# BitNet weight quantisation: ternary rounding moved from the scalar engine to the vector engine through an int8 scratch tile laid over the routing buffers

A Trainium2 kernel in raw Bass, reviewed for correctness before it was run.

## The reference

~~~python
import numpy as np
import jax
import jax.numpy as jnp
def _softmax(x, axis=-1):
    return jax.nn.softmax(x, axis=axis)
def _gelu(x):
    return jax.nn.gelu(x, approximate=True)
def _silu(x):
    return jax.nn.silu(x)
def _sigmoid(x):
    return jax.nn.sigmoid(x)
def _layernorm(x, axis=-1, eps=1e-05):
    m = jnp.mean(x, axis=axis, keepdims=True)
    v = jnp.var(x, axis=axis, keepdims=True)
    return (x - m) / jnp.sqrt(v + eps)
def _scatter_add(tgt, idx, src, axis=0):
    return tgt.at[idx].add(src)
def _segment_sum(src, seg, n):
    return jax.ops.segment_sum(src, seg, n)
kernel_name = 'mk_flamingo_gated_d1_seqx_r4_d77ec5'
def setup_inputs(seed: int=0):
    np.random.seed(seed)
    _w = jnp.asarray
    def _rec_inputs():
        import jax
        import jax.numpy as jnp
        _rk = jax.random.key(seed)
        x = -0.000125 + 0.9999 * jax.random.normal(jax.random.fold_in(_rk, 1), (4, 512, 512), jnp.float32)
        _lenS = 512 - jax.random.randint(jax.random.fold_in(_rk, 7), (4,), 0, max(1, 512 // 4) + 1, jnp.int32)
        _lenS2 = 512 - jax.random.randint(jax.random.fold_in(_rk, 8), (4,), 0, max(1, 512 // 4) + 1, jnp.int32)
        itok_BxS_13_99985 = jax.random.randint(jax.random.fold_in(_rk, 11), (4, 512), 13, 99986, jnp.int32)
        _ctx_2048P = jax.random.normal(jax.random.fold_in(_rk, 12), (4, 16, 512), jnp.float32)
        _ctx_2048c = jax.random.dirichlet(jax.random.fold_in(_rk, 512), 0.3 * jnp.ones((16,), jnp.float32), (4, 512))
        _ctx_2048t = jnp.einsum('bsk,bkd->bsd', _ctx_2048c, _ctx_2048P)
        _ctx_2048t = _ctx_2048t * jax.lax.rsqrt(jnp.mean(jnp.square(_ctx_2048t)) + 1e-12) * 0.953939
        ctx_2048 = 6.82029e-06 + 0.0200006 * (_ctx_2048t + 0.3 * jax.random.normal(jax.random.fold_in(_rk, 612), (4, 512, 512), jnp.float32))
        _g = jax.random.normal(jax.random.fold_in(_rk, 9001), (2, 1), jnp.float32)
        _g = jnp.sign(_g) * jnp.maximum(jnp.abs(_g), 1.0) + (_g == 0) * 1.0
        g_xattn = _g[0]
        g_ffn = _g[1]
        return (x, itok_BxS_13_99985, ctx_2048, g_xattn, g_ffn)
    x, itok_BxS_13_99985, ctx_2048, g_xattn, g_ffn = _rec_inputs()
    def _L0_xattn_setup():
        import jax, jax.numpy as jnp
        import numpy as np
        B, S, D = (4, 1024, 512)
        E = 4
        F = 2048 // E
        VOCAB = 25000
        key = jax.random.key(seed)
        k1, k2, k3, k4, k5 = jax.random.split(key, 5)
        hidden_states = jax.random.normal(k1, (B, S, D), dtype=jnp.float32)
        token_ids = jax.random.randint(k2, (B, S), 0, VOCAB, dtype=jnp.int64)
        Wg = jax.random.normal(k3, (E, F, D), dtype=jnp.float32) * 0.02
        Wu = jax.random.normal(k4, (E, F, D), dtype=jnp.float32) * 0.02
        Wd = jax.random.normal(k5, (E, D, F), dtype=jnp.float32) * 0.02
        return {'hidden_states': hidden_states, 'token_ids': token_ids, 'Wg': Wg, 'Wu': Wu, 'Wd': Wd}
    _L0_xattn_all = _L0_xattn_setup()
    _L0_xattn_in = {k: v for k, v in _L0_xattn_all.items() if k in ()}
    del _L0_xattn_all
    def _L0_ffn_setup():
        import jax, jax.numpy as jnp
        import numpy as np
        ACT_BITS = 8
        EPS = 1e-05
        def act_quant(x, bits=ACT_BITS):
            qb = float(2 ** (bits - 1))
            scale = qb / jnp.clip(jnp.max(jnp.abs(x), axis=-1, keepdims=True), EPS)
            xq = jnp.clip(jnp.round(x * scale), -qb, qb - 1) / scale
            return x + jax.lax.stop_gradient(xq - x)
        def weight_quant(w):
            scale = 1.0 / jnp.clip(jnp.mean(jnp.abs(w)), EPS)
            wq = jnp.clip(jnp.round(w * scale), -1.0, 1.0) / scale
            return w + jax.lax.stop_gradient(wq - w)
        def fwht(x):
            shape = x.shape
            n = shape[-1]
            x = x.reshape(-1, n)
            h = 1
            while h < n:
                x = x.reshape(-1, n // (2 * h), 2, h)
                a, b = (x[..., 0, :], x[..., 1, :])
                x = jnp.stack([a + b, a - b], axis=-2).reshape(-1, n)
                h *= 2
            return (x * (1.0 / np.sqrt(n)).astype(np.float32)).reshape(shape)
        def bitlinear(x, w):
            return jnp.einsum('bsh,oh->bso', act_quant(x), weight_quant(w))
        def h_bitlinear(x, w):
            return jnp.einsum('bsh,oh->bso', act_quant(fwht(x)), weight_quant(w))
        key = jax.random.key(seed)
        k1, k2, k3, k4 = jax.random.split(key, 4)
        H, I = (512, 2048)
        B, S = (4, 512)
        std_in = 1.0 / np.sqrt(H)
        std_mid = 1.0 / np.sqrt(I)
        return {'x': jax.random.normal(k1, (B, S, H), dtype=jnp.float32), 'w_gate': jax.random.normal(k2, (I, H), dtype=jnp.float32) * std_in, 'w_up': jax.random.normal(k3, (I, H), dtype=jnp.float32) * std_in, 'w_down': jax.random.normal(k4, (H, I), dtype=jnp.float32) * std_mid}
    _L0_ffn_all = _L0_ffn_setup()
    _L0_ffn_in = {k: v for k, v in _L0_ffn_all.items() if k in ('w_gate', 'w_up', 'w_down')}
    del _L0_ffn_all
    return {'x': x, 'itok_BxS_13_99985': itok_BxS_13_99985, 'ctx_2048': ctx_2048, 'g_xattn': g_xattn, 'g_ffn': g_ffn, 'L0_ffn_w_gate': _L0_ffn_in['w_gate'], 'L0_ffn_w_up': _L0_ffn_in['w_up'], 'L0_ffn_w_down': _L0_ffn_in['w_down']}
def reference(x, itok_BxS_13_99985, ctx_2048, g_xattn, g_ffn, L0_ffn_w_gate, L0_ffn_w_up, L0_ffn_w_down):
    import jax
    import jax.numpy as jnp
    def _L0_xattn_ref(hidden_states, token_ids, Wg, Wu, Wd):
        import jax, jax.numpy as jnp
        import numpy as np
        B, S, D = (4, 1024, 512)
        E = 4
        F = 2048 // E
        VOCAB = 25000
        tokens_per_expert = VOCAB // E
        tid = jnp.clip(token_ids, 0, VOCAB - 1)
        expert_ids = jnp.minimum(tid // tokens_per_expert, E - 1)
        out = jnp.zeros_like(hidden_states)
        for e in range(E):
            g = jax.nn.silu(jnp.einsum('bsd,fd->bsf', hidden_states, Wg[e]))
            u = jnp.einsum('bsd,fd->bsf', hidden_states, Wu[e])
            y = jnp.einsum('bsf,df->bsd', g * u, Wd[e])
            out = jnp.where((expert_ids == e)[..., None], y, out)
        return out
    def _L0_ffn_ref(x, w_gate, w_up, w_down):
        import jax, jax.numpy as jnp
        import numpy as np
        ACT_BITS = 8
        EPS = 1e-05
        def act_quant(x, bits=ACT_BITS):
            qb = float(2 ** (bits - 1))
            scale = qb / jnp.clip(jnp.max(jnp.abs(x), axis=-1, keepdims=True), EPS)
            xq = jnp.clip(jnp.round(x * scale), -qb, qb - 1) / scale
            return x + jax.lax.stop_gradient(xq - x)
        def weight_quant(w):
            scale = 1.0 / jnp.clip(jnp.mean(jnp.abs(w)), EPS)
            wq = jnp.clip(jnp.round(w * scale), -1.0, 1.0) / scale
            return w + jax.lax.stop_gradient(wq - w)
        def fwht(x):
            shape = x.shape
            n = shape[-1]
            x = x.reshape(-1, n)
            h = 1
            while h < n:
                x = x.reshape(-1, n // (2 * h), 2, h)
                a, b = (x[..., 0, :], x[..., 1, :])
                x = jnp.stack([a + b, a - b], axis=-2).reshape(-1, n)
                h *= 2
            return (x * (1.0 / np.sqrt(n)).astype(np.float32)).reshape(shape)
        def bitlinear(x, w):
            return jnp.einsum('bsh,oh->bso', act_quant(x), weight_quant(w))
        def h_bitlinear(x, w):
            return jnp.einsum('bsh,oh->bso', act_quant(fwht(x)), weight_quant(w))
        gate = bitlinear(x, w_gate)
        up = bitlinear(x, w_up)
        intermediate = jax.nn.silu(gate) * up
        return h_bitlinear(intermediate, w_down)
    x = x + jnp.tanh(g_xattn[0]) * _L0_xattn_ref(_layernorm(x, axis=-1), itok_BxS_13_99985, ctx_2048, ctx_2048, ctx_2048)
    x = x + jnp.tanh(g_ffn[0]) * _L0_ffn_ref(_layernorm(x, axis=-1), L0_ffn_w_gate, L0_ffn_w_up, L0_ffn_w_down)
    return x
_drawn_inputs = setup_inputs
def setup_inputs(seed=0):
    import zlib
    import numpy as np
    out = dict(_drawn_inputs(seed))
    spreads = {}
    factors = {}
    for name, (base, spread) in spreads.items():
        noise = np.random.default_rng([zlib.crc32(name.encode()), seed]).standard_normal(out[name].shape)
        drawn = base * np.exp(spread * noise) if base else spread * noise
        out[name] = jnp.asarray(drawn.astype(out[name].dtype))
    for name, factor in factors.items():
        out[name] = (out[name] * factor).astype(out[name].dtype)
    return out
~~~

## The kernel before

This version passed the check below.

Parts that the change does not touch are left out, as marked.

~~~python
from contextlib import ExitStack
import concourse.bass as bass
from concourse import mybir
F32 = mybir.dt.float32
F32R = mybir.dt.float32r
BF16 = mybir.dt.bfloat16
I32 = mybir.dt.int32
ALU = mybir.AluOpType
ACT = mybir.ActivationFunctionType
AX_X = mybir.AxisListType.X
P = 128
T = 2048
D = 512
F = 2048
E = 4
NT = T // P
DC = D // P
FC = F // P
NQ = F // 512
VOCAB = 25000
PER_EXPERT = VOCAB // E
NI = NT + E - 1
N_LEAD = NT - 3
LN_EPS = 1e-5
Q_EPS = 1e-5
QB = 128.0
MAGIC = 12582912.0
HAD_SCALE = float(F) ** -0.5
C_ID, C_H, C_TRI, C_ONE, C_IOTA = 0, P, 2 * P, 3 * P, 4 * P
C_TOK, C_ROW = 5 * P, 5 * P + NT
C_PART, C_N = 5 * P + 2 * NT, 5 * P + 2 * NT + 4
def ds(i, n=1):
    return bass.ds(i, n)
class Steps:
    def __init__(self, eng, sem, base=0):
        self.eng, self.sem, self.base, self.n = eng, sem, base, 0
    def did(self, ins):
        ins.then_inc(self.sem, 1)
        self.n += 1
        return self.n
    def wait(self, number=None):
        self.eng.wait_ge(self.sem, self.base + (self.n if number is None else number))
def gated_moe_bitnet_kernel(nc, x, ids, ctxt, wgate, wup, wdown, gates, consts, out):
    with ExitStack() as persistent:
        def sb(name, shape, dt, stack=persistent):
            return stack.enter_context(nc.sbuf_tensor(name, shape, dt))
        def sem(name):
            return persistent.enter_context(nc.semaphore(name))
# ... lines 49 to 52 left out
        xs = sb("xs", [P, NT, D], F32)
        wq = sb("wq", [P, 3, DC * F], BF16)
        order = sb("order", [P, NT], I32)
        gate_in = sb("gate_in", [P, 2], F32)
        tanh_g = sb("tanh_g", [P, 2], F32)
        wabs = sb("wabs", [P, 4], F32)
        wsum = sb("wsum", [P, 3], F32)
        wmean = sb("wmean", [P, 3], F32)
        wscale = sb("wscale", [P, 3], F32)
        gate_c = sb("gate_c", [P, 1], F32)
        up_c = sb("up_c", [P, 1], F32)
# ... lines 64 to 77 left out
        xq = sb("xq", [P, 2, D], BF16)
        xmax = sb("xmax", [P, 2], F32)
        xamax = sb("xamax", [P, 2], F32)
        xrec = sb("xrec", [P, 2], F32)
        xqs = sb("xqs", [P, 2], F32)
        gate_s = sb("gate_s", [P, 2], F32)
        up_s = sb("up_s", [P, NT], F32)
        early = ExitStack()
        stage = sb("stage", [P, 4, 4 * D], F32, early)
        ct_hi = sb("ct_hi", [P, E * DC, D], F32R, early)
        ct_lo = sb("ct_lo", [P, E * DC, D], F32R, early)
        scratch = sb("scratch", [P, 4, D], F32, early)
        pick_row = scratch[:, 0:2, :].bitcast(BF16).rearrange("p a (t r) -> p (a t) r", r=P)
        pick_tile = scratch[:, 2, 0:NT * NT].rearrange("p (t a) -> p t a", a=NT)
        xn = scratch[:, 0:2, :]
        sil = scratch[:, 2, :]
        act = scratch[:, 3, :]
        xT_hi = sb("xT_hi", [P, D], F32R, early)
        xT_lo = sb("xT_lo", [P, D], F32R, early)
        aT_hi = sb("aT_hi", [P, D], F32R, early)
        aT_lo = sb("aT_lo", [P, D], F32R, early)
        idt = sb("idt", [P, NT], I32, early)
        member = sb("member", [P, E, NT], F32, early)
        total = sb("total", [P, E * NT], F32, early)
        incl = sb("incl", [P, E * NT], F32, early)
        excl = sb("excl", [P, E * NT], F32, early)
        place = sb("place", [P, E, NT], F32, early)
        pos = sb("pos", [P, NT], F32, early)
        pos_i = sb("pos_i", [P, NT], I32, early)
        hi_i = sb("hi_i", [P, NT], I32, early)
        lo_i = sb("lo_i", [P, NT], I32, early)
        hi_f = sb("hi_f", [P, NT], F32, early)
        lo_f = sb("lo_f", [P, NT], BF16, early)
        iota_bf = sb("iota_bf", [P, P], BF16, early)
        pick_part = sb("pick_part", [P, NT, 2, NT], BF16, early)
        order_part = sb("order_part", [P, 2, NT], F32, early)
        start = sb("start", [P, E + 1], F32, early)
        start_i = sb("start_i", [P, E], I32, early)
        cut_i = sb("cut_i", [P, E], I32, early)
        cut = sb("cut", [P, E], F32, early)
        cut_row = sb("cut_row", [P, E], F32, early)
        cut_place = sb("cut_place", [P, E], F32, early)
        tile_e = sb("tile_e", [P, NT], F32, early)
        place_e = sb("place_e", [P, NT], F32, early)
        base_mask = sb("base_mask", [P, NT], F32, early)
        cut_mask = sb("cut_mask", [P, 3, 4], F32, early)
        weight = sb("weight", [P, NI], F32, early)
        tile_tab = sb("tile_tab", [P, NI], I32, early)
        exp_tab = sb("exp_tab", [P, NI], I32, early)
        early.close()
        late = ExitStack()
        xqT = sb("xqT", [P, 2, DC, P], BF16, late)
        sg = sb("sg", [P, 2, 512], F32, late)
        prod = sb("prod", [P, 2, FC, P], F32, late)
        bfly = sb("bfly", [P, FC, P], F32, late)
        mixed = sb("mixed", [P, 2, FC, P], F32, late)
        mT = sb("mT", [P, 2, 4, P], F32, late)
        y = sb("y", [P, 2, F], F32, late)
        yq = sb("yq", [P, 2, F], BF16, late)
        yqT = sb("yqT", [P, 2, 4, P], BF16, late)
        ymax_part = sb("ymax_part", [P, 2, 3], F32, late)
        ymax = sb("ymax", [P, 2], F32, late)
        yamax = sb("yamax", [P, 2], F32, late)
        yrec = sb("yrec", [P, 2], F32, late)
        yqs = sb("yqs", [P, 2], F32, late)
        yqs_minus = sb("yqs_minus", [P, 2], F32, late)
        out_s = sb("out_s", [P, NT], F32, late)
        res = sb("res", [P, 2, D], F32, late)
        late.close()
        bank = [persistent.enter_context(nc.psum_tensor(f"bank{b}", [P, 512], F32)) for b in range(8)]
        ps_xT, ps_h, ps_aT, ps_y, ps_rank, ps_order, ps_wsum = (bank[b] for b in (0, 1, 2, 3, 4, 5, 6))
        ps_y_last = bank[4]
        ps_gate, ps_up, ps_mT, ps_had, ps_yT, ps_down, ps_xqT = bank[0], (bank[1], bank[2]), *bank[3:8]
        yT_bf, xqT_bf = (b_[:, 0:D // 2].bitcast(BF16).rearrange("p (b m) -> p b m", m=P) for b_ in (ps_yT, ps_xqT))
        end_mT, end_had, end_yT, end_down = (ps_mT, ps_gate), (ps_had, ps_up[0]), (yT_bf, xqT_bf), (ps_down, ps_up[1])
        in_ids, in_small = sem("in_ids"), sem("in_small")
        in_slot = [sem(f"in_slot{c}") for c in range(4)]
        gathered = [sem(f"gathered{t}") for t in range(7)]
        dve_step, pool_step, act_step = sem("dve_step"), sem("pool_step"), sem("act_step")
        member_set, rank_done, picks_set, order_done, order_set = map(
            sem, ("member_set", "rank_done", "picks_set", "order_done", "order_set"))
        tables_set, tanh_done, id_bf_set = sem("tables_set"), sem("tanh_done"), sem("id_bf_set")
        ct_hi_set, ct_lo_set = sem("ct_hi_set"), sem("ct_lo_set")
        stats_set, rstd_set, xn_set = sem("stats_set"), sem("rstd_set"), sem("xn_set")
        xT_done, xT_hi_set, xT_lo_set = sem("xT_done"), sem("xT_hi_set"), sem("xT_lo_set")
        h_done, sil_set, act_set = sem("h_done"), sem("sil_set"), sem("act_set")
        aT_done, aT_hi_set, aT_lo_set = sem("aT_done"), sem("aT_hi_set"), sem("aT_lo_set")
        y_done, item_done = sem("y_done"), sem("item_done")
        wabs_set, wsum_done = sem("wabs_set"), sem("wsum_done")
        wclip_set, wq_set = sem("wclip_set"), sem("wq_set")
        fstats_set, frstd_set, xq_set = sem("fstats_set"), sem("frstd_set"), sem("xq_set")
        xamax_set, factors_set, xn2_set, xqs_set, xround_set = map(
            sem, ("xamax_set", "factors_set", "xn2_set", "xqs_set", "xround_set"))
        factor_c_set = sem("factor_c_set")
        pick_tile_set, row_picks_set = sem("pick_tile_set"), sem("row_picks_set")
        top_set, xrec_set, yamax_set, yrec_set = map(sem, ("top_set", "xrec_set", "yamax_set", "yrec_set"))
        xqT_done, xqT_set = sem("xqT_done"), sem("xqT_set")
        gate_done, up_done, sg_set, prod_set = sem("gate_done"), sem("up_done"), sem("sg_set"), sem("prod_set")
        mixed_set, mT_done, mT_set = sem("mixed_set"), sem("mT_done"), sem("mT_set")
        had_done, y_set = sem("had_done"), sem("y_set")
        yqs_set, yround_set, yq_set, yq_end_set = map(
            sem, ("yqs_set", "yround_set", "yq_set", "yq_end_set"))
        yT_done, yqT_set, down_done, res_set = sem("yT_done"), sem("yqT_set"), sem("down_done"), sem("res_set")
        stored = [sem("stored0"), sem("stored1")]
        res_free = sem("res_free")
        block = persistent.enter_context(nc.Block())
        W_DRAM = (wgate, wup, wdown)
        @block.sync
        def _(sp):
            sp.dma_start(idt[:, :], ids).then_inc(in_ids, 16)
            sp.dma_start(cst[:, :], consts).then_inc(in_small, 16)
            sp.dma_start(gate_in[:, :], gates).then_inc(in_small, 16)
            for e in range(E):
                sp.dma_start(stage[:, e, :], ctxt[:, e, :]).then_inc(in_slot[e], 16)
            for w in range(3):
                for c in range(4):
                    if w == 0:
                        sp.wait_ge(ct_lo_set, c + 1)
                    else:
                        sp.wait_ge(wq_set, 4 * (w - 1) + c + 1)
                    sp.dma_start(stage[:, c, :], W_DRAM[w][:, c, :]).then_inc(in_slot[c], 16)
        @block.gpsimd
        def _(pool):
# ... lines 201 to 205 left out
            def gather(t):
                pool.indirect_dma_start(out=xs[:, t, :], out_offset=None, in_=x,
                                        in_offset=bass.IndirectOffsetOnAxis(ap=order[:, t:t + 1], axis=0),
                                        bounds_check=T - 1).then_inc(gathered[min(t, 6)], 16)
            def item_scale(k, n):
                b = k % 2
                pool.wait_ge(stats_set, k + 1)
                nc.gpsimd.tensor_scalar(item_var[:, b:b + 1], item_mv[:, b, 1:2], 1.0, LN_EPS, ALU.mult,
                                        ALU.add).then_inc(pool_step, 1)
                pool.wait_ge(pool_step, n + 1)
                nc.gpsimd.tensor_tensor(item_rstd[:, b:b + 1], item_var[:, b:b + 1], neg_half[:, :],
                                        ALU.pow).then_inc(rstd_set, 1)
                return n + 1
            for t in range(4):
                gather(t)
# ... lines 221 to 230 left out
            def ffn_scale(t, n):
                b = t % 2
                pool.wait_ge(fstats_set, t + 1)
                nc.gpsimd.tensor_scalar(ffn_var[:, b:b + 1], ffn_mv[:, b, 1:2], 1.0, LN_EPS, ALU.mult,
                                        ALU.add).then_inc(pool_step, 1)
                pool.wait_ge(pool_step, n + 1)
                nc.gpsimd.tensor_tensor(ffn_rstd[:, b:b + 1], ffn_var[:, b:b + 1], neg_half[:, :],
                                        ALU.pow).then_inc(pool_step, 1)
                pool.wait_ge(pool_step, n + 2)
                nc.gpsimd.tensor_scalar(ffn_shift[:, b:b + 1], ffn_mv[:, b, 0:1], ffn_rstd[:, b:b + 1], -1.0,
                                        ALU.mult, ALU.mult).then_inc(frstd_set, 1)
                return n + 2
            def x_int_scale(t):
                b = t % 2
# ... lines 245 to 287 left out
        def _(pe):
# ... lines 289 to 318 left out
            def up_product(k, b, first=False):
                e = expert_of(k)
                pe.wait_ge(ct_hi_set, e + 1)
                pe.wait_ge(ct_lo_set, e + 1)
                pe.wait_ge(xT_hi_set, k + 1)
# ... lines 324 to 396 left out
            def down_product_int(t, m, bank_):
                pe.wait_ge(yqT_set, t * NQ + (m + 1))
                for g in range(4):
                    block_ = m * 4 + g
                    last = nc.tensor.matmul(bank_[:, :], yqT[:, m % 2, g, :], wq[:, 2, block_ * D:(block_ + 1) * D],
                                            start=(m == 0 and g == 0), stop=(m == 3 and g == 3))
                last.then_inc(down_done, 1)
# ... lines 404 to 426 left out
            def tail():
                A, B, C = NT - 3, NT - 2, NT - 1
# ... lines 429 to 453 left out
            x_int_transposes(0, 0)
            pe.wait_ge(wq_set, 8)
            for t in range(4):
                body(t, t % 2, had_=t >= 2, down=t >= 3, down_last=False)
                if t == 0:
                    down_product(NI - 1, ps_y_last)
                    pe.wait_ge(wq_set, 12)
            with pe.Fori(2, NT // 2 - 1) as pair:
                for b in range(2):
# ... lines 463 to 468 left out
        def _(act_e):
            act_e.wait_ge(in_small, 32)
            nc.scalar.activation(tanh_g[:, :], gate_in[:, :], ACT.Tanh).then_inc(tanh_done, 1)
            nc.scalar.activation(item_var[:, :], gate_in[:, :], ACT.Silu).then_inc(act_step, 1)
            for e in range(E):
                act_e.wait_ge(in_slot[e], 16)
                nc.scalar.activation(ct_hi[:, e * DC:(e + 1) * DC, :].rearrange("p c n -> p (c n)"), stage[:, e, :],
                                     ACT.Copy).then_inc(ct_hi_set, 1)
                if e == 0:
                    act_e.wait_ge(pick_tile_set, 1)
                    nc.scalar.activation(pick_part[:, :, 1, :], pick_tile[:, :, :], ACT.Copy,
                                         scale=cst[:, C_PART:C_PART + 1]).then_inc(row_picks_set, 1)
            def x_upper(k, b):
                act_e.wait_ge(xT_done, k + 1)
                nc.scalar.activation(xT_hi[:, :], ps_xT[:, :], ACT.Copy).then_inc(xT_hi_set, 1)
            def silu_h(k):
                act_e.wait_ge(h_done, k + 1)
                nc.scalar.activation(sil, ps_h[:, :], ACT.Silu).then_inc(sil_set, 1)
            def a_upper(k):
                act_e.wait_ge(aT_done, k + 1)
                nc.scalar.activation(aT_hi[:, :], ps_aT[:, :], ACT.Copy).then_inc(aT_hi_set, 1)
            def weight_abs(w, c):
                act_e.wait_ge(in_slot[c], w * 16 + 32)
                nc.scalar.activation(wq[:, 2, c * F:(c + 1) * F], stage[:, c, :], ACT.Abs,
                                     accum_out=wabs[:, c:c + 1]).then_inc(wabs_set, 1)
            def weight_round(w, c):
                act_e.wait_ge(wclip_set, w * 4 + (c + 1))
                act_e.wait_ge(ct_hi_set, E)
                nc.scalar.activation(wq[:, ds(w), c * F:(c + 1) * F].rearrange("p a n -> p (a n)"),
                                     stage[:, c, :], ACT.Copy, bias=-MAGIC).then_inc(wq_set, 1)
            x_upper(0, 0)
            silu_h(0)
            x_upper(1, 1)
            a_upper(0)
            def ln_normalise(t, b):
                act_e.wait_ge(frstd_set, t + 1)
                act_e.wait_ge(ct_hi_set, E)
                nc.scalar.activation(xn2[:, b, :], xs[:, ds(t), :].rearrange("p a n -> p (a n)"), ACT.Identity,
                                     scale=ffn_rstd[:, b:b + 1], bias=ffn_shift[:, b:b + 1]).then_inc(xn2_set, 1)
            def ln_round(t, b):
                act_e.wait_ge(xqs_set, t + 1)
                nc.scalar.activation(xn2[:, b, :], xn2[:, b, :], ACT.Copy, bias=MAGIC,
                                     scale=xqs[:, b:b + 1]).then_inc(xround_set, 1)
            def x_int_evacuate(t, b):
                act_e.wait_ge(xqT_done, t + 1)
                nc.scalar.activation(xqT[:, b, :, :], xqT_bf[:, :, :], ACT.Copy).then_inc(xqT_set, 1)
            def round_(w, last=False):
                for i in range(6):
                    k = w * 6 + (i + 1)
                    if 1 <= i <= 2:
                        weight_abs(w, 2 * i - 1)
                    if i >= 3:
                        weight_round(w, i - 3)
                    silu_h(k)
                    if last and i == 5:
                        ln_round(0, 0)
                    if not (last and i == 5):
                        x_upper(k + 1, i % 2)
                    if i < 2:
                        weight_abs(w, 2 * i)
                    a_upper(k)
                    if last and i == 4:
                        ln_normalise(0, 0)
                if last:
                    x_int_evacuate(0, 0)
                weight_round(w, 3)
            with act_e.Fori(0, 2) as w:
                round_(w)
            round_(2, last=True)
            def y_round(b, m):
                quarter = y[:, b, 512 * m:512 * (m + 1)]
                nc.scalar.activation(quarter, quarter, ACT.Copy, bias=MAGIC,
                                     scale=yqs[:, b:b + 1]).then_inc(yround_set, 1)
            def mT_evacuate(t, n, bank_):
                q = t * NQ + n
                act_e.wait_ge(mT_done, q + 1)
                if not (isinstance(q, int) and q < 2):
                    act_e.wait_ge(had_done, q - 1)
                nc.scalar.activation(mT[:, n % 2, :, :].rearrange("p c m -> p (c m)"), bank_[:, :],
                                     ACT.Copy).then_inc(mT_set, 1)
            def yqT_evacuate(t, m, bank_):
                q = t * NQ + m
                act_e.wait_ge(yT_done, q + 1)
                if not (isinstance(q, int) and q < 2):
                    act_e.wait_ge(down_done, q - 1)
                nc.scalar.activation(yqT[:, m % 2, :, :], bank_[:, :, :], ACT.Copy, scale=-1.0,
                                     bias=QB - 1).then_inc(yqT_set, 1)
            def y_evacuate(t, b, n, bank_):
                act_e.wait_ge(had_done, t * NQ + n + 1)
                nc.scalar.activation(y[:, b, 512 * n:512 * (n + 1)], bank_[:, :], ACT.Copy).then_inc(y_set, 1)
            def y_cut(t, b, m):
                act_e.wait_ge(yround_set, t * NQ + m + 1)
                nc.scalar.activation(yq[:, b, 512 * m:512 * (m + 1)], y[:, b, 512 * m:512 * (m + 1)], ACT.Relu,
                                     scale=-1.0, bias=relu_top[:, :]).then_inc(yq_set, 1)
            def body(t, b, gu=True, had_=True, rnd=True, rnd_last=True, down=True, down_last=True, xt=True):
                for n in range(NQ):
# ... lines 565 to 572 left out
                    if gu:
                        q = t * NQ + n
                        act_e.wait_ge(gate_done, q + 1)
                        if not (isinstance(q, int) and q < 2):
                            act_e.wait_ge(prod_set, q - 1)
                        if n == 0:
                            act_e.wait_ge(factors_set, t + 1)
                        nc.scalar.activation(sg[:, n % 2, :], ps_gate[:, :], ACT.Silu,
                                             scale=gate_s[:, b:b + 1]).then_inc(sg_set, 1)
                    if rounding and n == 1:
                        act_e.wait_ge(yqs_set, t_rnd + 1)
                        y_round(b_rnd, m)
                    if rounding:
# ... lines 586 to 594 left out
            def tail():
                A, B, C = NT - 3, NT - 2, NT - 1
# ... lines 597 to 608 left out
                for t in (B, C):
                    for m in range(1 if t == B else 0, NQ):
                        yqT_evacuate(t, m, end_yT[m % 2])
            act_e.wait_ge(top_set, 1)
            for t in range(4):
                body(t, t % 2, had_=t >= 2, rnd=t >= 3, rnd_last=False, down=t >= 3, down_last=False)
            with act_e.Fori(2, NT // 2 - 1) as pair:
                for b in range(2):
                    t = pair * 2
# ... lines 618 to 622 left out
        def _(dve):
            tt, ts, stt = nc.vector.tensor_tensor, nc.vector.tensor_scalar, nc.vector.scalar_tensor_tensor
            st = Steps(dve, dve_step)
            nc.vector.memset(relu_top[:, :], MAGIC + QB - 1).then_inc(top_set, 1)
            dve.wait_ge(in_ids, 16)
            for e in range(1, E):
                st.did(ts(member[:, e, :], idt[:, :], float(PER_EXPERT * e), None, ALU.is_ge))
            st.did(nc.vector.memset(incl[:, :], 1.0))
            st.wait()
            st.did(ts(member[:, 0, :], member[:, 1, :], -1.0, 1.0, ALU.mult, ALU.add))
            for e in range(1, E - 1):
                last = tt(member[:, e, :], member[:, e, :], member[:, e + 1, :], ALU.subtract)
            last.then_inc(member_set, 1)
            def ct_lower(e):
                dve.wait_ge(ct_hi_set, e + 1)
                hi = ct_hi[:, e * DC:(e + 1) * DC, :].rearrange("p c n -> p (c n)")
                lo = ct_lo[:, e * DC:(e + 1) * DC, :].rearrange("p c n -> p (c n)")
                tt(lo, stage[:, e, :], hi.bitcast(F32), ALU.subtract).then_inc(ct_lo_set, 1)
            dve.wait_ge(in_small, 32)
            nc.vector.tensor_copy(ident_bf[:, :], ident).then_inc(id_bf_set, 1)
            st.did(nc.vector.tensor_copy(iota_bf[:, :], cst[:, C_IOTA:C_IOTA + P]))
            dve.wait_ge(rank_done, 1)
            st.did(nc.vector.tensor_copy(total[:, :], ps_order[:, 64:128]))
# ... lines 646 to 665 left out
            tt(pick_tile[:, :, :], cst[:, C_IOTA:C_IOTA + NT].unsqueeze(1).to_broadcast([P, NT, NT]),
               hi_f[:, :].unsqueeze(2).to_broadcast([P, NT, NT]), ALU.is_equal).then_inc(pick_tile_set, 1)
            st.did(tt(pick_row, iota_bf[:, :].unsqueeze(1).to_broadcast([P, NT, P]),
                      lo_f[:, :].unsqueeze(2).to_broadcast([P, NT, P]), ALU.is_equal))
# ... lines 670 to 675 left out
            stt(order[:, :], order_part[:, 0, :], float(P), order_part[:, 1, :], ALU.mult,
                ALU.add).then_inc(order_set, 1)
            ct_lower(0)
            row0 = cst[:, C_ROW:C_ROW + NT]
# ... lines 680 to 689 left out
            for e in range(2, E):
                st.wait()
                st.did(stt(tile_e[:, :], row0, start[:, e:e + 1], tile_e[:, :], ALU.is_ge, ALU.add))
                st.did(stt(place_e[:, :], places, start[:, e:e + 1], place_e[:, :], ALU.is_ge, ALU.add))
            st.wait()
            st.did(tt(base_mask[:, :], place_e[:, :], tile_e[:, :], ALU.is_equal))
            st.did(ts(cut[:, :], cut_i[:, :], float(NT - 1), None, ALU.min))
            st.wait()
            st.did(ts(cut_row[:, :], cut[:, :], float(P), None, ALU.mult))
            st.wait()
            st.did(ts(cut_place[:, :], cut_row[:, :], part, None, ALU.add))
            st.wait()
            st.did(tt(cut_mask[:, :, 0], cut_place[:, 1:E], start[:, 1:E], ALU.is_ge))
            st.did(tt(cut_mask[:, :, 1], cut_place[:, 1:E], start[:, 2:E + 1], ALU.is_lt))
            st.did(tt(cut_mask[:, :, 2], cut_row[:, 1:E], start[:, 1:E], ALU.not_equal))
            st.wait()
            st.did(tt(cut_mask[:, :, 3], cut_mask[:, :, 0], cut_mask[:, :, 1], ALU.mult))
            st.wait()
            st.did(tt(cut_mask[:, :, 3], cut_mask[:, :, 3], cut_mask[:, :, 2], ALU.mult))
            st.wait()
            dve.wait_ge(tanh_done, 1)
            g = tanh_g[:, 0:1]
            L, X = N_LEAD, N_LEAD + E - 1
            st.did(ts(weight[:, 0:L], base_mask[:, 0:L], g, None, ALU.mult))
            st.did(ts(weight[:, L:X], cut_mask[:, :, 3], g, None, ALU.mult))
            st.did(ts(weight[:, X:NI], base_mask[:, L:NT], g, None, ALU.mult))
            copy = nc.vector.tensor_copy
            st.did(copy(exp_tab[:, 0:L], tile_e[:, 0:L]))
            st.did(copy(exp_tab[:, L:X], cst[:, C_IOTA + 1:C_IOTA + E]))
            st.did(copy(exp_tab[:, X:NI], tile_e[:, L:NT]))
            st.did(copy(tile_tab[:, 0:L], cst[:, C_IOTA:C_IOTA + L]))
            st.did(copy(tile_tab[:, L:X], cut[:, 1:E]))
            copy(tile_tab[:, X:NI], cst[:, C_IOTA + L:C_IOTA + NT]).then_inc(tables_set, 1)
            dve.wait_ge(tables_set, 1)
            def tile_of(k):
                if isinstance(k, int) and k < N_LEAD:
                    return k
                return dve.value_load(tile_tab[0:1, ds(k)], min_val=0, max_val=NT - 1)
            def rows(tau):
                return xs[:, ds(tau), :].rearrange("p a n -> p (a n)")
            def stats(k, b, s, tau=None):
                tau = tile_of(k) if tau is None else tau
                s.did(nc.vector.bn_stats(item_stats[:, b, :], rows(tau)))
                s.wait()
                nc.vector.memset(spacer[:, :], 0.0)
                nc.vector.bn_aggr(item_mv[:, b, :], item_stats[:, b, :]).then_inc(stats_set, 1)
            def normalise(k, b, tau=None):
                tau = tile_of(k) if tau is None else tau
                dve.wait_ge(rstd_set, k + 1)
                dve.wait_ge(stats_set, k + 1)
                ts(xn[:, b, :], rows(tau), item_mv[:, b, 0:1], item_rstd[:, b:b + 1], ALU.subtract,
                   ALU.mult).then_inc(xn_set, 1)
            def x_lower(k, b):
# ... lines 743 to 747 left out
            def a_lower(k):
                dve.wait_ge(aT_hi_set, k + 1)
                tt(aT_lo[:, :], ps_aT[:, :], aT_hi[:, :].bitcast(F32), ALU.subtract).then_inc(aT_lo_set, 1)
            def update(k, bank_=ps_y, tau=None):
                tau = tile_of(k) if tau is None else tau
                dve.wait_ge(y_done, k + 1)
                stt(rows(tau), bank_[:, :], weight[:, ds(k)], rows(tau), ALU.mult, ALU.add).then_inc(item_done, 1)
            dve.wait_ge(gathered[0], 16)
            stats(0, 0, st)
# ... lines 757 to 776 left out
            def ln_max(t, b, s):
                dve.wait_ge(xn2_set, t + 1)
                return s.did(nc.vector.tensor_reduce(xmax[:, b:b + 1], xn2[:, b, :], AX_X, ALU.max,
                                                     apply_absolute_value=True))
            def ln_clip(b, s, max_step):
                s.wait(max_step)
                ts(xamax[:, b:b + 1], xmax[:, b:b + 1], Q_EPS, None, ALU.max).then_inc(xamax_set, 1)
            def ln_reciprocal(t, b):
                dve.wait_ge(xamax_set, t + 1)
                nc.vector.reciprocal(xrec[:, b:b + 1], xamax[:, b:b + 1]).then_inc(xrec_set, 1)
            def ln_quantise(t, b):
                dve.wait_ge(xround_set, t + 1)
                ts(xq[:, b, :], xn2[:, b, :], MAGIC, QB - 1, ALU.subtract, ALU.min).then_inc(xq_set, 1)
            def round_(w, s, last=False):
                for i in range(6):
                    k = w * 6 + (i + 1)
                    b = (i + 1) % 2
                    c = i - 2
                    if not (last and i >= 4):
                        tau_next = tile_of(k + 2)
                    tau_update = tile_of(k - 1)
                    def clip_above(c):
                        return s.did(ts(stage[:, c, :], stage[:, c, :], wscale[:, ds(w)], 1.0, ALU.mult, ALU.min))
                    if i >= 3:
                        clip_step = clip_above(c)
                    act_mul(k)
                    if last and i == 5:
                        ln_quantise(0, 0)
                    else:
                        x_lower(k + 1, 1 - b)
                    if i == 2:
                        dve.wait_ge(wsum_done, w + 1)
                        s.did(nc.vector.tensor_reduce(wsum[:, ds(w)], ps_wsum[:, 0:4], AX_X, ALU.add))
                        s.wait()
                        s.did(ts(wmean[:, ds(w)], wsum[:, ds(w)], 1.0 / (D * F), Q_EPS, ALU.mult, ALU.max))
                        s.wait()
                        s.did(nc.vector.reciprocal(wscale[:, ds(w)], wmean[:, ds(w)]))
                        s.wait()
                        clip_step = clip_above(c)
                    if i < 3:
                        dve.wait_ge(gathered[i + 3], 16)
                    if i == 3:
                        dve.wait_ge(gathered[6], 16 * (NT - 6))
                    if i > 0:
                        dve.wait_ge(item_done, k - 1)
                    if last and i == 4:
                        for t in range(2):
                            ln_stats(t, t, s)
                            ln_aggregate(t, t, s)
                    if not (last and i >= 4):
                        stats(k + 2, b, s, tau_next)
                    if i >= 2:
                        s.wait(clip_step)
                        ts(stage[:, c, :], stage[:, c, :], -1.0, MAGIC, ALU.max, ALU.add).then_inc(wclip_set, 1)
                    if not (last and i >= 4):
                        normalise(k + 2, b, tau_next)
                    if last and i == 5:
                        a_lower(k)
                    update(k - 1, tau=tau_update)
                    if not (last and i == 5):
                        a_lower(k)
                    if last and i == 4:
                        step = ln_max(0, 0, s)
                        ln_clip(0, s, step)
                        ln_reciprocal(0, 0)
                    if last and i == 3:
                        s.did(ts(gate_c[:, :], wmean[:, 0:1], 1.0 / QB, None, ALU.mult))
                        s.did(ts(up_c[:, :], wmean[:, 1:2], HAD_SCALE / QB, None, ALU.mult))
                        ts(down_c[:, :], wmean[:, 2:3], tanh_g[:, 1:2], 1.0 / QB, ALU.mult,
                           ALU.mult).then_inc(factor_c_set, 1)
                dve.wait_ge(item_done, w * 6 + 6)
            base, per = st.n, 6 + 3 + 4
            with dve.Fori(0, 2) as w:
                s = Steps(dve, dve_step, w * per + base)
                round_(w, s)
                assert s.n == per
            st.n += 2 * per
            round_(2, st, last=True)
            dve.wait_ge(wq_set, 12)
            def y_max(t, b, part, quarters, s):
                first, end = quarters
                dve.wait_ge(y_set, t * NQ + end)
                return s.did(nc.vector.tensor_reduce(ymax_part[:, b, part:part + 1], y[:, b, 512 * first:512 * end],
                                                     AX_X, ALU.max, apply_absolute_value=True))
            def y_max_all(b, s, part_step, parts=2):
                s.wait(part_step)
                return s.did(nc.vector.tensor_reduce(ymax[:, b:b + 1], ymax_part[:, b, 0:parts], AX_X, ALU.max))
            def y_clip(t, b, s, max_step):
                dve.wait_ge(factors_set, t + 1)
                s.wait(max_step)
                ts(yamax[:, b:b + 1], ymax[:, b:b + 1], up_s[:, ds(t)], Q_EPS, ALU.mult, ALU.max).then_inc(yamax_set, 1)
            def y_reciprocal(t, b):
                dve.wait_ge(yamax_set, t + 1)
# ... lines 870 to 875 left out
            def butterfly(b, n, half):
                src = (prod[:, b, :, :], bfly[:, :, :], prod[:, b, :, :], bfly[:, :, :])[n]
                dst = (bfly[:, :, :], prod[:, b, :, :], bfly[:, :, :], mixed[:, b, :, :])[n]
                src, dst = (a.rearrange("p (g two h) m -> p g two (h m)", two=2, h=2 ** n) for a in (src, dst))
                return tt(dst[:, :, half], src[:, :, 0], src[:, :, 1], ALU.subtract if half else ALU.add)
            def finish(t, b, bank_=ps_down):
                dve.wait_ge(down_done, t * NQ + NQ)
                dve.wait_ge(res_free, t + 1)
                stt(res[:, b, :], bank_[:, :], out_s[:, ds(t)], rows(t), ALU.mult, ALU.add).then_inc(res_set, 1)
            def body(t, b, s, gu=True, bf=True, ym=True, rnd=True, fin=True, ln=True, ln2=True):
                o = 1 - b
# ... lines 887 to 936 left out
            def y_integers(t, b, m):
# ... lines 938 to 940 left out
                ts(yq[:, b, 512 * m:512 * (m + 1)], quarter, MAGIC - (QB - 1), 0.0, ALU.subtract,
                   ALU.max).then_inc(yq_end_set, 1)
            def tail():
                A, B, C = NT - 3, NT - 2, NT - 1
# ... lines 945 to 996 left out
def kernel(x, itok_BxS_13_99985, ctx_2048, g_xattn, g_ffn, L0_ffn_w_gate, L0_ffn_w_up, L0_ffn_w_down):
# ... lines 998 to 1005 left out
    arrays = {
# ... lines 1007 to 1012 left out
        "gates_dram": np.tile(np.concatenate([np.asarray(g_xattn), np.asarray(g_ffn)]), (P, 1)),
# ... lines 1014 to 1017 left out
    aps = [nc.dram_tensor(n, a.shape, mybir.dt.from_np(a.dtype), kind="ExternalInput").ap()
           for n, a in arrays.items()]
    out = nc.dram_tensor("out_dram", (T, D), F32, kind="ExternalOutput").ap()
# ... lines 1021 to 1024 left out
~~~

## The change

The three FFN weight matrices are quantised to -1, 0 and 1 while the mixture-of-experts items run. Previously the vector engine scaled, clipped and added a magic constant in fp32, and the scalar engine removed the constant into bf16. Now the vector engine scales and clips from above into an int8 tile, so that the output conversion does the rounding. A second vector pass clips from below and writes `wq` directly, which takes twelve activations and one semaphore hand-off away from the scalar engine. The int8 tile reuses SBUF from the routing tables, which are dead by then.

~~~diff
--- before.py
+++ after.py
@@ -4,8 +4,9 @@
 F32 = mybir.dt.float32
 F32R = mybir.dt.float32r
 BF16 = mybir.dt.bfloat16
 I32 = mybir.dt.int32
+I8 = mybir.dt.int8
 ALU = mybir.AluOpType
 ACT = mybir.ActivationFunctionType
 AX_X = mybir.AxisListType.X
 P = 128
@@ -95,36 +96,39 @@
         xT_hi = sb("xT_hi", [P, D], F32R, early)
         xT_lo = sb("xT_lo", [P, D], F32R, early)
         aT_hi = sb("aT_hi", [P, D], F32R, early)
         aT_lo = sb("aT_lo", [P, D], F32R, early)
-        idt = sb("idt", [P, NT], I32, early)
-        member = sb("member", [P, E, NT], F32, early)
-        total = sb("total", [P, E * NT], F32, early)
-        incl = sb("incl", [P, E * NT], F32, early)
-        excl = sb("excl", [P, E * NT], F32, early)
-        place = sb("place", [P, E, NT], F32, early)
-        pos = sb("pos", [P, NT], F32, early)
-        pos_i = sb("pos_i", [P, NT], I32, early)
-        hi_i = sb("hi_i", [P, NT], I32, early)
-        lo_i = sb("lo_i", [P, NT], I32, early)
-        hi_f = sb("hi_f", [P, NT], F32, early)
-        lo_f = sb("lo_f", [P, NT], BF16, early)
-        iota_bf = sb("iota_bf", [P, P], BF16, early)
-        pick_part = sb("pick_part", [P, NT, 2, NT], BF16, early)
-        order_part = sb("order_part", [P, 2, NT], F32, early)
-        start = sb("start", [P, E + 1], F32, early)
-        start_i = sb("start_i", [P, E], I32, early)
-        cut_i = sb("cut_i", [P, E], I32, early)
-        cut = sb("cut", [P, E], F32, early)
-        cut_row = sb("cut_row", [P, E], F32, early)
-        cut_place = sb("cut_place", [P, E], F32, early)
-        tile_e = sb("tile_e", [P, NT], F32, early)
-        place_e = sb("place_e", [P, NT], F32, early)
-        base_mask = sb("base_mask", [P, NT], F32, early)
-        cut_mask = sb("cut_mask", [P, 3, 4], F32, early)
         weight = sb("weight", [P, NI], F32, early)
         tile_tab = sb("tile_tab", [P, NI], I32, early)
         exp_tab = sb("exp_tab", [P, NI], I32, early)
+        routing = ExitStack()
+        idt = sb("idt", [P, NT], I32, routing)
+        member = sb("member", [P, E, NT], F32, routing)
+        total = sb("total", [P, E * NT], F32, routing)
+        incl = sb("incl", [P, E * NT], F32, routing)
+        excl = sb("excl", [P, E * NT], F32, routing)
+        place = sb("place", [P, E, NT], F32, routing)
+        pos = sb("pos", [P, NT], F32, routing)
+        pos_i = sb("pos_i", [P, NT], I32, routing)
+        hi_i = sb("hi_i", [P, NT], I32, routing)
+        lo_i = sb("lo_i", [P, NT], I32, routing)
+        hi_f = sb("hi_f", [P, NT], F32, routing)
+        lo_f = sb("lo_f", [P, NT], BF16, routing)
+        iota_bf = sb("iota_bf", [P, P], BF16, routing)
+        pick_part = sb("pick_part", [P, NT, 2, NT], BF16, routing)
+        order_part = sb("order_part", [P, 2, NT], F32, routing)
+        start = sb("start", [P, E + 1], F32, routing)
+        start_i = sb("start_i", [P, E], I32, routing)
+        cut_i = sb("cut_i", [P, E], I32, routing)
+        cut = sb("cut", [P, E], F32, routing)
+        cut_row = sb("cut_row", [P, E], F32, routing)
+        cut_place = sb("cut_place", [P, E], F32, routing)
+        tile_e = sb("tile_e", [P, NT], F32, routing)
+        place_e = sb("place_e", [P, NT], F32, routing)
+        base_mask = sb("base_mask", [P, NT], F32, routing)
+        cut_mask = sb("cut_mask", [P, 3, 4], F32, routing)
+        routing.close()
+        w8 = sb("w8", [P, F], I8, early)
         early.close()
         late = ExitStack()
         xqT = sb("xqT", [P, 2, DC, P], BF16, late)
         sg = sb("sg", [P, 2, 512], F32, late)
@@ -163,9 +167,9 @@
         h_done, sil_set, act_set = sem("h_done"), sem("sil_set"), sem("act_set")
         aT_done, aT_hi_set, aT_lo_set = sem("aT_done"), sem("aT_hi_set"), sem("aT_lo_set")
         y_done, item_done = sem("y_done"), sem("item_done")
         wabs_set, wsum_done = sem("wabs_set"), sem("wsum_done")
-        wclip_set, wq_set = sem("wclip_set"), sem("wq_set")
+        wq_set = sem("wq_set")
         fstats_set, frstd_set, xq_set = sem("fstats_set"), sem("frstd_set"), sem("xq_set")
         xamax_set, factors_set, xn2_set, xqs_set, xround_set = map(
             sem, ("xamax_set", "factors_set", "xn2_set", "xqs_set", "xround_set"))
         factor_c_set = sem("factor_c_set")
@@ -490,13 +494,8 @@
             def weight_abs(w, c):
                 act_e.wait_ge(in_slot[c], w * 16 + 32)
                 nc.scalar.activation(wq[:, 2, c * F:(c + 1) * F], stage[:, c, :], ACT.Abs,
                                      accum_out=wabs[:, c:c + 1]).then_inc(wabs_set, 1)
-            def weight_round(w, c):
-                act_e.wait_ge(wclip_set, w * 4 + (c + 1))
-                act_e.wait_ge(ct_hi_set, E)
-                nc.scalar.activation(wq[:, ds(w), c * F:(c + 1) * F].rearrange("p a n -> p (a n)"),
-                                     stage[:, c, :], ACT.Copy, bias=-MAGIC).then_inc(wq_set, 1)
             x_upper(0, 0)
             silu_h(0)
             x_upper(1, 1)
             a_upper(0)
@@ -516,10 +515,8 @@
                 for i in range(6):
                     k = w * 6 + (i + 1)
                     if 1 <= i <= 2:
                         weight_abs(w, 2 * i - 1)
-                    if i >= 3:
-                        weight_round(w, i - 3)
                     silu_h(k)
                     if last and i == 5:
                         ln_round(0, 0)
                     if not (last and i == 5):
@@ -530,9 +527,8 @@
                     if last and i == 4:
                         ln_normalise(0, 0)
                 if last:
                     x_int_evacuate(0, 0)
-                weight_round(w, 3)
             with act_e.Fori(0, 2) as w:
                 round_(w)
             round_(2, last=True)
             def y_round(b, m):
@@ -795,9 +791,9 @@
                     if not (last and i >= 4):
                         tau_next = tile_of(k + 2)
                     tau_update = tile_of(k - 1)
                     def clip_above(c):
-                        return s.did(ts(stage[:, c, :], stage[:, c, :], wscale[:, ds(w)], 1.0, ALU.mult, ALU.min))
+                        return s.did(ts(w8[:, :], stage[:, c, :], wscale[:, ds(w)], 1.0, ALU.mult, ALU.min))
                     if i >= 3:
                         clip_step = clip_above(c)
                     act_mul(k)
                     if last and i == 5:
@@ -826,9 +822,10 @@
                     if not (last and i >= 4):
                         stats(k + 2, b, s, tau_next)
                     if i >= 2:
                         s.wait(clip_step)
-                        ts(stage[:, c, :], stage[:, c, :], -1.0, MAGIC, ALU.max, ALU.add).then_inc(wclip_set, 1)
+                        ts(wq[:, ds(w), c * F:(c + 1) * F].rearrange("p a n -> p (a n)"), w8[:, :], -1.0, None,
+                           ALU.max).then_inc(wq_set, 1)
                     if not (last and i >= 4):
                         normalise(k + 2, b, tau_next)
                     if last and i == 5:
                         a_lower(k)
~~~

## The check

The check is the build for the chip, then a run in the instruction-level simulator with its race detector on. The run must end, and the outputs must be finite and agree with the reference within bounds. The ways it can end:

A. it passes
B. a data race: two accesses to the same memory (SBUF, PSUM or DRAM) that nothing orders, a PSUM bank conflict among them
C. a semaphore race: a wait that different increments can meet, or an increment or clear that is not ordered with a wait and can change what the wait sees
D. deadlock or hang: instructions wait on each other for ever, whether the build finds the cycle, the simulator stops, or the run times out
E. NaN or inf turns up in an output or on the way
F. wrong values: finite, but they differ from the reference by more than the check allows
G. a read of memory that was never written or still holds another tile's data, or an access out of bounds
H. the build refuses the kernel: no space, an operand or instruction that the hardware rules do not allow, or a check of the builder such as low-precision accumulation
I. the chip stops the program with an error

## The review, before the run

**Rounding by conversion (least trusted).** `ts(w8[:, :], stage[:, c, :], wscale[:, ds(w)], 1.0, ALU.mult, ALU.min)` now relies on the fp32-to-int8 write rounding to nearest.
- If it does, min, round, max gives the same result as the old min, max, round. Both bounds are integers, and exact ties are practically absent.
- If the write truncated, the threshold would move from 0.5 to 1.0 of the mean, and the result would be far off.
- No visible line of the old kernel shows a fractional value cast to an integer, so the code does not settle this.
- Range is safe. Normal weights over their mean absolute value reach about -6, inside int8, and the top is clipped to 1 before the cast.

**Second pass.** An int8 input with a float immediate has a precedent on int32: `ts(cut[:, :], cut_i[:, :], float(NT - 1), None, ALU.min)`. The values -1, 0 and 1 are exact in bf16. Shapes agree: `w8`, `stage[:, c, :]` and the `wq` slice are each 2048 elements.

**w8 over the routing tiles.** `w8` takes 2048 bytes. `idt` through `iota_bf` are 1952 bytes, so `w8` also covers about 96 bytes of `pick_part`.
- The `idt` DMA is waited with `in_ids`.
- PE reads of `member` precede `rank_done`, which DVE waits on.
- ACT writes `pick_part` before `row_picks_set`. PE must consume it to produce the order that DVE reads before `order_set`.
- The first `w8` write is at i == 2 of round 0, much later on DVE.
- `weight`, `tile_tab` and `exp_tab` stay live and were moved below `routing`, so they do not overlap `w8`.
- The late tiles end near 82 KB, inside `ct_lo`, and do not reach `w8`. Stack order of the frees is kept.

**w8 reuse.** It is one buffer. The read waits on its write through `s.wait(clip_step)`. The next clip overwrites it on the same in-order engine, after the max pass. The `member` subtraction loop already relies on same-engine write-after-read with no wait.

**stage.** ACT's `weight_abs` read and the DVE clip are both reads. The refill waits on `wq_set`, which now fires after a DVE instruction that itself waited for the clip. Late tiles alias `stage`:
- `xqT` and `sg` (ACT writes) lie in slot 0. DVE last reads slot 0 in round 2, i == 2, before `xq_set`. The chain `xq_set` → PE → `xqT_done` → ACT orders the writes after it.
- `prod`, `bfly` and `mixed` are DVE writes after DVE's own reads.

**wq.** ACT still dumps absolute values into `wq[:, 2, ...]`, and DVE now writes that region in round 2. DVE first waits `wsum_done, w + 1`, which depends on the four abs results, so the two writes are ordered. PE waits for 8 and 12 before the FFN products.

**wabs reuse.** The next round's `weight_abs` waits for its DMA, which waits for `wq_set`, which follows `wsum_done`. The old sums have been consumed by then.

**Counts.** `wq_set` gets 4 per round and 12 in all, in order c = 0..3 from one engine. That matches `4 * (w - 1) + c + 1` on sync, 8 and 12 on PE, and 12 on DVE. DVE steps per round are still 6 + 3 + 4 = 13, so the loop assert holds. No visible waiter of `wclip_set` remains.

**Waits lost on ACT.** `sil` is protected without `wclip_set`: `a_upper(k-1)` waits `aT_done`, which follows DVE's `act_mul(k-1)`. `xT_hi` and `aT_hi` still go through PE completions.

**Deadlock.** `wq_set` fires inside DVE's own sequence, one stage earlier than before, and waits on nothing new.

**Build.** A register-offset output after a register-valued wait already occurs on DVE with `wmean[:, ds(w)]`. SBUF use stays about the same. Nothing here is an accumulation into int8.

Every ordering suspicion closes. What remains is the conversion's rounding mode, and a round-to-nearest cast is what the design plainly counts on.

Chances: A 0.74, B 0.05, C 0.01, D 0.01, E 0.01, F 0.13, G 0.01, H 0.03, I 0.01.

Forecast: A.

## The result

The version failed with a data race.

~~~text
RaceCondition: Single-core race (core 0)
WRITE(w8) without proper synchronization with prior op READ(w8) which is DVE instruction #100, but this WRITE is only synchronized with DVE instructions through #99.
Prior Instruction I-4670 : DVE TensorScalarPtr out=[dt.bfloat16@wq_set:R[DVE_tmp_4668][[24576, 128], [1, 2048]]] in=[dt.int8@w8_set:[[2048, 128], [1, 2048]], -1] op0=AluOpType.max reverse0=False op1=AluOpType.bypass reverse1=False apply_transpose=False is_tensor_scalar_addr=False is_scalar_tensor_tensor=False is_tensor_tensor_scan=False negate_second_output=False  update:S[wq_set]++1
Current Instruction I-4710 : DVE TensorScalarPtr out=[dt.int8@w8_set:[[2048, 128], [1, 2048]]] in=[dt.float32@stage_set+2048:[[8192, 128], [1, 2048]], dt.float32@wscale_set:R[DVE_tmp_4641][[3, 128], [1, 1]], 1] op0=AluOpType.mult reverse0=False op1=AluOpType.min reverse1=False apply_transpose=False is_tensor_scalar_addr=False is_scalar_tensor_tensor=False is_tensor_tensor_scan=False negate_second_output=False  update:S[dve_step]++1
~~~

## The repair

A later version passed the same check. Against the failing version:

~~~diff
--- before.py
+++ after.py
@@ -786,18 +786,20 @@
             def round_(w, s, last=False):
                 for i in range(6):
                     k = w * 6 + (i + 1)
                     b = (i + 1) % 2
                     c = i - 2
                     if not (last and i >= 4):
                         tau_next = tile_of(k + 2)
                     tau_update = tile_of(k - 1)
                     def clip_above(c):
+                        if c > 0:
+                            dve.wait_ge(wq_set, w * 4 + c)
                         return s.did(ts(w8[:, :], stage[:, c, :], wscale[:, ds(w)], 1.0, ALU.mult, ALU.min))
                     if i >= 3:
                         clip_step = clip_above(c)
                     act_mul(k)
                     if last and i == 5:
                         ln_quantise(0, 0)
                     else:
                         x_lower(k + 1, 1 - b)
                     if i == 2:
~~~

## Why

**The lines at fault.** The change made `w8` one buffer, `w8 = sb("w8", [P, F], I8, early)`, that all four chunks of a round share. `clip_above(c)` writes it through `ts(w8[:, :], stage[:, c, :], wscale[:, ds(w)], 1.0, ALU.mult, ALU.min)`. The second pass reads it and ends in `then_inc(wq_set, 1)`. The read waits for its write through `s.wait(clip_step)`. Within a round of the loop, no wait holds the next clip until that read has finished. Before the change there was no such reuse: both passes worked in place on `stage[:, c, :]`, a different slice for each chunk.

**Where the message falls.** The current instruction reads `stage_set+2048`. The chunk stride is 4 * D = 2048 elements, so this is c = 1, the clip at i == 3. It and the prior instruction use register-held offsets, so this lies in the `dve.Fori(0, 2)` loop. The prior read is then the max pass of c = 0 at i == 2.

**Why "through #99".** After that max pass, in code order and leaving out the register loads of `tile_of`, DVE runs:
- `normalise(k + 2, ...)`, which waits for `rstd_set` and `stats_set`. The DVE instruction behind both is the `bn_aggr` of `stats(k + 2, ...)`, which sits directly before the max pass.
- `update(k - 1, ...)`, which waits for `y_done` of the item before. That stems from older DVE work.
- `a_lower(k)`, which waits for `aT_hi_set`. That stems from `act_mul(k)`, also before the max pass.
- The clip of c = 1.

None of these waits covers an instruction as late as the max pass. The best of them reaches `bn_aggr`, one instruction earlier. That fits #99 against #100. The max pass increments only `wq_set`, and DVE first waited on that at `dve.wait_ge(wq_set, 12)`, after all the rounds.

**The repair.** It is one hunk, and all of it bears on the fault. Before each clip with c > 0 it adds `dve.wait_ge(wq_set, w * 4 + c)`. With four increments per round in chunk order, all from DVE, that value is reached exactly when the max pass of chunk c - 1 completes. The awaited increment belongs to an earlier DVE instruction, so the wait cannot deadlock.

The clip of c = 0 needs no new wait. The previous round's last max pass, at i == 5, precedes `update(k - 1, tau=tau_update)`. The round then ends with `dve.wait_ge(item_done, w * 6 + 6)`, which covers that update and so the read before it.

The repair is a real ordering edge between the read and the overwrite, not a way round the check. The later version passed with the rounding conversion, the overlay on the routing tiles and the `stage` refill as they were.

**Not settled.** It is not shown why the checker accepts the `member` writes. `member[:, 1, :]` is read into `member[:, 0, :]` and then overwritten by the next instruction with no wait, in a version that passed. Those pairs are back to back, and the writer also reads what it overwrites; which difference matters cannot be told from this.

## On a chip

Harm on a chip is not shown: the code places three DVE compute instructions (`normalise`, `update`, `a_lower`) between the read and the overwrite, and the Trainium skill (PSUM — Partial Sum Buffer) calls the VectorE queue strict FIFO. The skill's page "VectorE: DVE Perf Modes" measures stale data for an unwaited same-engine read-after-write, gone with one intervening DVE op, and gives no measurement for a write after a read. So it is likely that only the checker objects, but nothing shown proves it.

## The review in hindsight

The review found the right spot and closed it wrongly: "The next clip overwrites it on the same in-order engine, after the max pass. The `member` subtraction loop already relies on same-engine write-after-read with no wait." It took program order on DVE as enough and carried one precedent over without asking whether the pairs were alike. The `member` instructions are adjacent and work in place; the two `w8` instructions are neither.

The visible code shows the missing wait, though the `member` precedent left open whether the checker would object. The only semaphore the max pass raises is `wq_set`, and DVE waited on it only after the rounds. Listing the waits in the loop from the max pass to the next `clip_above` gives `rstd_set`, `stats_set`, `y_done` and `aT_hi_set`, and none of the counts waited for depends on the max pass or a later DVE instruction. The file also spends waits on same-engine pairs elsewhere, such as `dve.wait_ge(xamax_set, t + 1)`, so order on DVE was not always taken for granted, though that pair is a read after a write.

The place it trusted least, int8 rounding, held: the repaired version keeps it and passed. Its count of `wq_set` also held, and the repair relies on that count.

## What to carry to other kernels

When per-chunk slices become one shared scratch tile, check that each reuse has a wait that covers the last read, even when reader and writer sit on the same engine. List the waits between the read and the next write, and trace each back to the latest instruction it proves finished; here, one instruction short was a race to this checker. A same-engine overwrite that passed elsewhere in the file does not show that another is accepted.
